# A change to a kernel

A Trainium2 kernel in raw Bass. Each change is traced through the code before it is run; then its result is given, and at the end why.

## The inputs

From the reference program:

~~~python
kernel_name = 'mk_seq_postln_d1_jaxref_r4_88f30e'
~~~

The reference program's inputs, by name, type and shape:

~~~text
L0_attn_x: float32 [16, 512, 256]
L0_attn_qkv_w: float32 [768, 256]
L0_attn_proj_w: float32 [256, 256]
L0_attn_proj_b: float32 [256]
L0_attn_slopes: float32 [16]
L0_ffn_routing_W: float32 [8, 256]
L0_ffn_expert_bias: float32 [8]
L0_ffn_sW1: float32 [256, 128]
L0_ffn_sb1: float32 [128]
L0_ffn_sW2: float32 [128, 256]
L0_ffn_sb2: float32 [256]
L0_ffn_rW1: float32 [8, 256, 128]
L0_ffn_rb1: float32 [8, 128]
L0_ffn_rW2: float32 [8, 128, 256]
L0_ffn_rb2: float32 [8, 256]
~~~

## The kernel

This version passes the check below. Parts that the changes do not touch are left out, as marked.

~~~python
from contextlib import ExitStack
import numpy as np
import concourse.bass as bass
from concourse import mybir
ALU = mybir.AluOpType
ACT = mybir.ActivationFunctionType
F32 = mybir.dt.float32
BF16 = mybir.dt.bfloat16
F16 = mybir.dt.float16
F32R = mybir.dt.float32r
U32 = mybir.dt.uint32
AX = mybir.AxisListType.X
NB, T, C = 16, 512, 256
H, D = 16, 16
E = 8
NC = NB * 32
# ... lines 17 to 41 left out
RANK = 77
PLACE = 77
SCATTER = (78, 82)
UP = (74, 75)
GATE = 77
DOWN = (87, 89)
BASE_OUT = 90
EXPS = 94
# ... lines 50 to 66 stand in the diff
BLOCK_OF = {32 * LAST_OF[g] + at + int(j * per): FIRST_BLOCK[g] + j
# ... lines 68 to 73 stand in the diff
        + [(("route", 0), ROUTE, ROUTE), (("logits", 0), LOGITS, LOGITS), (("rank", 0), RANK, RANK),
           (("up", 0), UP[0], UP[-1])])
BANKB = [(("downb", 0), DOWNB), (("upb", 0), UPB), (("turnb", 0), TURNB)]
def due(s, at):
    b, r = divmod(s - at, 32)
    return b if r == 0 and 0 <= b < NB else -1
def group_due(s, at):
    b = due(s, at)
    return LAST_OF.index(b) if b in LAST_OF else -1
def block_due(s, at):
# ... lines 84 to 93 stand in the diff
            G[job, n] = k, uses[k]
            left[k], uses[k] = (end - FIRST) * 1000 + len(G) % 1000 + 1, uses[k] + 1
    return G
def build(nc, A, out):
    with ExitStack() as ctx:
        _build(nc, ctx, A, out)
def _build(nc, ctx, A, out):
    def sb(name, shape, dt=F32):
        return ctx.enter_context(nc.sbuf_tensor(name, shape, dt))
# ... lines 103 to 106 left out
    def sem(name):
        return ctx.enter_context(nc.semaphore(name))
# ... lines 109 to 112 left out
    xT = [sb(f"xT{i}", [128, 2, T]) for i in range(2)]
    wqkv = sb("wqkv", [128, 2, 768])
    wp = sb("wp", [128, 4, C])
    w1 = sb("w1", [128, 2, 128])
    w2 = sb("w2", [128, C])
    wb = [sb(f"wb{i}", [128, 513]) for i in range(3)]
    rw = sb("rw", [128, 2, 32])
    b1 = sb("b1", [128, 1])
    ebb = sb("ebb", [128, 4, E])
    on2 = sb("on2", [128, 128])
    sb2 = sb("sb2", [128, C])
    rb2 = [sb(f"rb2_{i}", [128, C]) for i in range(3)]
# ... lines 125 to 139 left out
    pvs = sb("pvs", [128, 6, T])
    rb = sb("rb", [128, 2, T])
    sc = sb("sc", [128, 2, 16])
# ... lines 143 to 155 stand in the diff
    one = sb("one", [128, 2, 4, E])
    ones2 = sb("ones2", [128, 2, 4, E])
    rm = sb("rm", [128, 2, 4])
    top2 = sb("top2", [128, NB, 2, 4])
    sp = sb("sp", [128, 6, 8 * max(GROUPS)])
    wkey = sb("wkey", [128, 4, E])
    both = sb("both", [128, 4, E], BF16)
    before = sb("before", [128, 2, 128], BF16)
# ... lines 164 to 168 left out
    wts = sb("wts", [128, NB, 2, 4])
    tk = sb("tk", [128, JMAX + TMAX + E * E])
    tab = sb("tab", [128, len(GROUPS), 2 * JMAX], U32)
    th = sb("th", [128, T])
    zb = sb("zb", [128, T])
    hs = sb("hs", [128, T])
    xg = [sb(f"xg{i}", [128, 2, C]) for i in range(3)]
    xgT = [sb(f"xgT{i}", [128, 2, ROWS]) for i in range(2)]
# ... lines 177 to 182 stand in the diff
    pT = ps("pT", [128, 2, T])
    pV = ps("pV", [128, T])
    pG = [ps(f"pG{i}", [128, T]) for i in range(NG)]
    d_part = [dr(f"d_part{i}", [2, H, D, 2, T], F32) for i in range(2)]
    d_bias = [dr("d_qbias", [2 * NBOUND, H, T], F32), dr("d_kbias", [2 * NBOUND + 2, H, T], F32)]
    d_m = dr("d_m", [2, 4, 4, 2, 4, 32], F32)
    d_sum = [dr(f"d_sum{i}", [4, T], F32) for i in range(2)]
    d_x = [dr(f"d_x{g}", [E * REGION, C], F32) for g in range(2)]
    d_y = [dr(f"d_y{g}", [NBLOCKS[g] * ROWS, C], F32) for g in range(len(GROUPS))]
# ... lines 192 to 197 stand in the diff
    msk = lgT[:, :].bitcast(BF16)[:, 0:128].rearrange("p (a j) -> p a j", a=2)
    wide = max(JMAX * E, 8 * max(GROUPS) * (E - 1))
    tb = hs[:, 0:wide + 4 * E]
    tj = hs[:, wide + 4 * E:wide + 4 * E + 4 * JMAX].rearrange("p (k j) -> p k j", k=4)
    xsum = hs[:, T - 8 * max(GROUPS):T]
# ... lines 203 to 205 left out
    l_qkv, l_xT, l_rope, l_sl, l_pos, l_id, l_x, l_w = (
        sem(n) for n in ("l_qkv", "l_xT", "l_rope", "l_sl", "l_pos", "l_id", "l_x", "l_w"))
    b_w, p_w = sem("b_w"), sem("p_w")
    rb_w, rb_in = sem("rb_w"), sem("rb_in")
    rows_w, pad_w, base_w = sem("rows_w"), sem("pad_w"), sem("base_w")
    y_w, out_w = ([sem(f"{n}{i}") for i in range(2)] for n in ("y_w", "out_w"))
    gg_in, bs_in = ([sem(f"{n}{i}") for i in range(2)] for n in ("gg_in", "bs_in"))
    xg_in = [sem(f"xg_in{i}") for i in range(3)]
    wb_in = [sem(f"wb_in{i}") for i in range(3)]
    qk_in = [sem(f"qk_in{i}") for i in range(4)]
    m_w, m_in, sum_w, sum_in, rec_w, rec_in = (
        [sem(f"{n}{i}") for i in range(2)] for n in ("m_w", "m_in", "sum_w", "sum_in", "rec_w", "rec_in"))
    s_s, s_max, s_t, s_exp, s_pv, s_ev = (sem(n) for n in ("s_s", "s_max", "s_t", "s_exp", "s_pv", "s_ev"))
    g_full, g_free = ([sem(f"{n}{i}") for i in range(NG)] for n in ("g_full", "g_free"))
# ... lines 220 to 226 stand in the diff
    s_th, s_hs, s_thb, s_hb, s_add, s_o = (sem(n) for n in ("s_th", "s_hs", "s_thb", "s_hb", "s_add", "s_o"))
    G = bank_uses()
    SETS = 6
    GROUP_OF_BLOCK = [g for g, n in enumerate(NBLOCKS) for _ in range(n)]
    def R(i):
        return rr[:, i, :, :]
    def over(x):
        return x.rearrange("p (t a) -> p t a", a=1).broadcast_to([128, 4, E])
    def bk(job, i, b):
        return G[(job, i), b][0]
    def full(job, i, b):
        return G[(job, i), b][1] + 1
# ... lines 239 to 242 left out
    def _(e):
# ... lines 244 to 249 left out
        def load_xT(b):
            if b > 1:
                e.wait_ge(g_full[bk("qk", 3, b - 2)], full("qk", 3, b - 2))
                e.wait_ge(g_full[bk("v", 1, b - 2)], full("v", 1, b - 2))
            e.dma_start(xT[b % 2][:, :, :], A["xT"].rearrange("(c p) n -> p c n", p=128)[:, :, b * T:(b + 1) * T]
                        ).then_inc(l_xT, 16)
        def load_x(b):
            if b:
                e.wait_ge(s_x1, b)
            e.dma_start(z[:, :, :], A["x"][b].rearrange("(t p) c -> p t c", p=128)).then_inc(l_x, 16)
# ... lines 260 to 316 left out
        def base_out(b):
            for j in range(2):
                e.wait_ge(g_free[bk("down", j, b)], full("down", j, b))
            e.dma_start(d_base[b].rearrange("(t p) c -> p t c", p=128), x1[b % 2][:, :, :]).then_inc(base_w, 16)
        def load_block(q):
            g = GROUP_OF_BLOCK[q]
            j = q - FIRST_BLOCK[g]
            if j == 0:
                e.wait_ge(s_tab, g + 1)
                e.wait_ge(rows_w, 16 * 8 * (LAST_OF[g] + 1))
# ... lines 327 to 329 left out
            if q > 2:
                e.wait_ge(g_full[bk("turnb", 0, q - 3)], full("turnb", 0, q - 3))
            e.dma_start(xg[q % 3][:, :, :], d_x[g % 2][bass.ds(row, ROWS), :].rearrange("(p k) c -> p k c", k=2)
                        ).then_inc(xg_in[q % 3], 16)
            if q > 2:
                e.wait_ge(g_full[bk("downb", 0, q - 3)], full("downb", 0, q - 3))
            e.dma_start(wb[q % 3][:, :], A["wb"][bass.ds(wrow, 128), :]).then_inc(wb_in[q % 3], 16)
# ... lines 337 to 342 stand in the diff
            e.wait_ge(g_free[bk("downb", 0, q)], full("downb", 0, q))
            e.dma_start(d_y[g][j * ROWS:(j + 1) * ROWS, :].rearrange("(p k) c -> p k c", k=2), yb[q % 2][:, :, :]
                        ).then_inc(y_w[q % 2], 16)
        def base_in(b):
            e.wait_ge(base_w, 16 * (b + 1))
            if b > 1:
                e.wait_ge(out_w[b % 2], 16 * (b // 2))
            e.dma_start(bs[b % 2][:, :, :], d_base[b].rearrange("(t p) c -> p t c", p=128)).then_inc(bs_in[b % 2], 16)
        e.dma_start(wqkv[:, :, :], A["qkv_wT"].rearrange("(c p) n -> p c n", p=128)).then_inc(l_qkv, 16)
        load_xT(0)
        e.dma_start(rope[:, 0, :], A["k_cos"]).then_inc(l_rope, 16)
        e.dma_start(rope[:, 1, :], A["k_sin"]).then_inc(l_rope, 16)
        e.dma_start(idf[:, :], A["k_idf"]).then_inc(l_id, 16)
        load_x(0)
        e.dma_start(wp[:, :, :], A["wp"]).then_inc(l_w, 16)
        e.dma_start(w1[:, :, :], A["w1"]).then_inc(l_w, 16)
        e.dma_start(w2[:, :], A["w2"]).then_inc(l_w, 16)
        e.dma_start(rw[:, :, :], A["rwT"]).then_inc(l_w, 16)
        e.dma_start(b1[:, :], A["b1"]).then_inc(l_w, 16)
        e.dma_start(bias2[0][E:E + 1, :], A["sb2"].rearrange("(a c) -> a c", a=1)).then_inc(l_w, 16)
        for t in range(4):
            e.dma_start(ebb[:, t, :], A["eb"].rearrange("(a c) -> a c", a=1).broadcast_to([128, E])).then_inc(l_w, 16)
        e.dma_start(bias2[0][0:E, :], A["rb2"]).then_inc(l_w, 16)
        e.dma_start(wkey[:, :, :], A["k_key"]).then_inc(l_w, 16)
        e.dma_start(before[:, :, :], A["k_before"]).then_inc(l_w, 16)
        e.dma_start(run0[:, :], A["k_run"]).then_inc(l_w, 16)
        e.dma_start(tk[:, :], A["k_tk"]).then_inc(l_w, 16)
        e.dma_start(th[:, 0:128], A["k_on2"]).then_inc(l_w, 16)
# ... lines 371 to 373 left out
        for s in range(FIRST, LAST):
# ... lines 375 to 387 left out
            if s == PREP:
                e.wait_ge(s_rb, 2)
                e.wait_ge(s_zero, 1)
                for k in range(2):
                    e.dma_start(d_rb.rearrange("(x r) c -> r x c", r=128)[k], bias2[1 + k]).then_inc(rb_w, 16)
                e.wait_ge(rb_w, 32)
                e.dma_start(sb2[0:2, :], d_rb[E * 128:E * 128 + 2, :]).then_inc(rb_in, 16)
# ... lines 395 to 403 left out
            for i in range(4):
                if (b := due(s, QK[i][-1] + PARTS_OUT)) >= 0:
                    parts_out(b, i)
            if (g := (s - ASSEMBLE) // 8) >= 0 and (s - ASSEMBLE) % 8 == 0 and g < 4 * NB:
                assemble(g)
            if (b := due(s, XT_LOAD)) > 0:
# ... lines 410 to 424 stand in the diff
            g = s // 8
            e.wait_ge(qk_in[g % 4], group_in(g))
            if s == 0:
                e.wait_ge(s_slope, 4)
            if s >= NSP:
                e.wait_ge(s_max, s - NSP + 1)
# ... lines 431 to 435 left out
        def score_block(s, k, a):
            i, t, hh = (s // 4) % 8, 2 * (s % 2) + k, (s // 2) % 2
            r, c0 = slice(64 * hh, 64 * hh + 64), t * 128 + 64 * a
            last = e.matmul(pS[:, 2 * (s % NSP) + k, c0:c0 + 64], tri[r, a, :], mAB[r, 1, i, :], start=False, stop=(a == 1))
            if k == 1 and a == 1:
                last.then_inc(s_s, 1)
        def turned_wait(d):
            g = d // 8
            e.wait_ge(m_in[g % 2], 64 * (g // 2 + 1))
            if d > 0:
                e.wait_ge(s_exp, d)
# ... lines 447 to 451 left out
        def turned_block(d, k, a):
            kt, i, hh = 2 * (d // 4 % 2) + k, 2 * (d // 8 % 4) + d % 2, d // 2 % 2
            r, c0 = slice(64 * hh, 64 * hh + 64), kt * 128 + 64 * a
            last = e.matmul(pT[:, k, c0:c0 + 64], tri[r, 2 + a, :], mAB[r, 0, i, :], start=False, stop=(a == 1))
            if k == 1 and a == 1:
                last.then_inc(s_t, 1)
        def weighted_values(w, k):
            g, b = w // 2, w // 8
            if k == 0:
                e.wait_ge(s_exp, 4 * w + 4)
                e.wait_ge(g_free[bk("v", 1, b)], full("v", 1, b))
# ... lines 463 to 466 left out
            for hh in range(4):
                h = (g % 4) * 4 + hh
                last = e.matmul(pV[32 * hh:32 * hh + 17, :], vv[b % 2][:, kt, :, h], ee[:, w % 2, k, hh, :],
# ... lines 470 to 472 left out
        def bank(job, i, b):
            n = G[(job, i), b][1]
            if n:
                e.wait_ge(g_free[bk(job, i, b)], n)
            return pG[bk(job, i, b)]
        def qk(b, i, c):
# ... lines 479 to 485 left out
            last = e.matmul(pG[bk("qk", i, b)][:, :], wqkv[:, c, col:col + 128], xT[b % 2][:, c, :],
                            start=(c == 0), stop=(c == 1))
            if c == 1:
                last.then_inc(g_full[bk("qk", i, b)], 1)
        def v(b, j, t):
            if t == 0:
                bank("v", j, b)
            for c in range(2):
                last = e.matmul(pG[bk("v", j, b)][:, t * C:(t + 1) * C],
                                xT[b % 2][:, c, (2 * j + t) * 128:(2 * j + t + 1) * 128],
                                wqkv[:, c, 512:768], start=(c == 0), stop=(c == 1))
            if t == 1:
                last.then_inc(g_full[bk("v", j, b)], 1)
        def proj(b, j, n):
# ... lines 500 to 505 left out
            for g in (2 * (n % 2), 2 * (n % 2) + 1):
                last = e.matmul(pG[bk("proj", j, b)][:, t * C:(t + 1) * C],
                                pvs[:, (4 * b + g) % SETS, (2 * j + t) * 128:(2 * j + t + 1) * 128],
                                wp[:, g, :], start=(g == 0), stop=(g == 3))
            if n == 3:
                last.then_inc(g_full[bk("proj", j, b)], 1)
        def turn(b, c):
            p = bank("turn", c, b)
            e.wait_ge(s_x1, b + 1)
            if b == 0:
                e.wait_ge(l_id, 16)
            for t in range(4):
                last = e.transpose(p[:, t * 128:t * 128 + 128], x1[b % 2][:, t, c * 128:c * 128 + 128], idf[:, :])
            last.then_inc(g_full[bk("turn", c, b)], 1)
        def route(b):
            p = bank("route", 0, b)
            for c in range(2):
# ... lines 523 to 529 stand in the diff
            p = bank("logits", 0, b)
            e.wait_ge(g_free[bk("route", 0, b)], full("route", 0, b))
            e.transpose(p[:, 0:128], lgT[:, :], idf[:, :]).then_inc(g_full[bk("logits", 0, b)], 1)
        def rank(b):
            p = bank("rank", 0, b)
# ... lines 535 to 540 left out
            for t in range(4):
                last = e.matmul(p[:, 32:40], before[:, 1, :], both[:, t, :], start=False, stop=(t == 3),
                                skip_group_check=True)
            last.then_inc(g_full[bk("rank", 0, b)], 1)
        def up(b, c):
            if c == 0:
# ... lines 547 to 553 stand in the diff
            p = bank("down", j, b)
            e.wait_ge(s_hs, b + 1)
            if b == 0:
                e.wait_ge(s_w2, 1)
                e.wait_ge(rb_in, 16)
            for k in range(2):
                t = 2 * j + k
                e.matmul(p[:, k * C:(k + 1) * C], hs[:, t * 128:t * 128 + 128], w2[:, :], start=True, stop=False)
                last = e.matmul(p[:, k * C:(k + 1) * C], on2[:, :].bitcast(F32R), sb2[:, :].bitcast(F32R),
                                start=False, stop=True)
            last.then_inc(g_full[bk("down", j, b)], 1)
        def turn_block(q):
            p = bank("turnb", 0, q)
            e.wait_ge(xg_in[q % 3], 16 * (q // 3 + 1))
            for k in range(2):
                for c in range(2):
                    c0 = c * ROWS + k * 128
                    last = e.transpose(p[:, c0:c0 + 128], xg[q % 3][:, k, c * 128:c * 128 + 128], idf[:, :])
            last.then_inc(g_full[bk("turnb", 0, q)], 1)
        def up_block(q):
            p = bank("upb", 0, q)
            e.wait_ge(g_free[bk("turnb", 0, q)], full("turnb", 0, q))
            e.wait_ge(wb_in[q % 3], 32 * (q // 3 + 1))
            for c in range(2):
                last = e.matmul(p[:, 0:ROWS], wb[q % 3][:, c * 128:c * 128 + 128], xgT[q % 2][:, c, :],
                                start=(c == 0), stop=(c == 1))
            last.then_inc(g_full[bk("upb", 0, q)], 1)
        def down_block(q):
            p = bank("downb", 0, q)
            e.wait_ge(s_hb, q + 1)
            for k in range(2):
                e.matmul(p[:, k * C:(k + 1) * C], zbb[q % 2][:, k * 128:k * 128 + 128], wb[q % 3][:, 256:512],
                         start=True, stop=False)
# ... lines 587 to 592 stand in the diff
                score_wait(s)
            if 0 <= d < NC:
                turned_wait(d)
            for k in range(2):
                if 0 <= s < NC:
# ... lines 598 to 606 left out
        for s in range(FIRST, LAST):
# ... lines 608 to 627 left out
            for c in range(2):
                if (b := due(s, TURN[c])) >= 0:
                    turn(b, c)
            if (b := due(s, ROUTE)) >= 0:
# ... lines 632 to 642 stand in the diff
                up_block(q)
            if (q := block_due(s, TURNB)) >= 0:
                turn_block(q)
    @block.vector
    def _(e):
        links = 0
        def link(ins):
            nonlocal links
            links += 1
            ins.then_inc(s_link, 1)
        def linked():
            e.wait_ge(s_link, links)
        def row_max(s):
            g, j, t = s // 8, (s // 2) % 4, 2 * (s % 2)
            e.wait_ge(s_s, s + 1)
            e.tensor_reduce(negm[:, g % 2, j, t:t + 2], pS[:, 2 * (s % NSP):2 * (s % NSP) + 2, :], AX, ALU.max, negate=True).then_inc(s_max, 1)
        def m_split(g):
            i = g % 2
            e.wait_ge(s_max, 8 * g + 8)
# ... lines 662 to 673 left out
        def scale_att(g):
            e.wait_ge(rec_in[g % 2], 64 * (g // 2 + 1))
            e.tensor_tensor(pvs[:, g % SETS, :], pvs[:, g % SETS, :], rb[:, g % 2, :], ALU.mult).then_inc(s_att, 1)
        def shuffle(b, i):
            e.wait_ge(g_free[bk("qk", i, b)], full("qk", i, b))
# ... lines 679 to 695 left out
        def residual(b, j):
            zz = z[:, 2 * j:2 * j + 2, :].rearrange("p t c -> p (t c)")
            e.wait_ge(l_x, 16 * (b + 1))
            e.wait_ge(g_full[bk("proj", j, b)], full("proj", j, b))
            e.tensor_tensor(zz, pG[bk("proj", j, b)][:, :], zz, ALU.add).then_inc(g_free[bk("proj", j, b)], 1)
            e.wait_ge(g_free[bk("proj", j, b)], full("proj", j, b))
            for t in (2 * j, 2 * j + 1):
                link(e.bn_stats(st[:, 0, t, :], z[:, t, :]))
        def variances(n, k):
            linked()
            for t in range(4):
                link(e.bn_aggr(mv[:, k, t, :], st[:, k, t, :]))
            linked()
            if n:
                e.wait_ge(s_pow[k], n)
            link(e.tensor_scalar(nm[:, k, :], mv[:, k, :, 0], -1.0, None, ALU.mult))
            linked()
            e.tensor_scalar(ve[:, k, :], mv[:, k, :, 1], EPS, None, ALU.add).then_inc(s_ve[k], 1)
        def logits(b):
            p = pG[bk("logits", 0, b)]
            e.wait_ge(g_full[bk("logits", 0, b)], full("logits", 0, b))
            e.tensor_tensor(R(0), p[:, 0:128].rearrange("p (t e) -> p t e", t=4)[:, :, 0:E], ebb[:, :, :],
                            ALU.add).then_inc(g_free[bk("logits", 0, b)], 1)
            e.wait_ge(g_free[bk("logits", 0, b)], full("logits", 0, b))
        def top(b, n):
            if n == 1:
                linked()
            link(e.tensor_reduce(top2[:, b, n, :], R(n), AX, ALU.max))
            linked()
            link(e.tensor_tensor(R(2), R(n), over(top2[:, b, n, :]), ALU.is_equal))
            linked()
            link(e.tensor_tensor(R(3), R(2), wkey[:, :, :], ALU.mult))
# ... lines 728 to 734 stand in the diff
            if n == 0:
                link(e.scalar_tensor_tensor(R(1), one[:, 0, :, :], -1e30, R(0), ALU.mult, ALU.add))
            else:
                e.tensor_tensor(both[:, :, :], one[:, 0, :, :], one[:, 1, :, :], ALU.add).then_inc(s_both, 1)
        def placed(b):
            p = pG[bk("rank", 0, b)]
            first = run0 if b == 0 or GROUP_OF[b] != GROUP_OF[b - 1] else run
            e.wait_ge(g_full[bk("rank", 0, b)], full("rank", 0, b))
# ... lines 743 to 745 left out
            e.tensor_tensor(run[:, :], p[:, 32:40], first[:, :], ALU.add).then_inc(g_free[bk("rank", 0, b)], 1)
# ... lines 747 to 752 left out
            if b > 1:
                e.wait_ge(rows_w, 16 * 8 * (b - 1))
            e.tensor_copy(pos[:, b % 2, :, :], place[:, b, :, :]).then_inc(s_pos, 1)
        def table(g):
# ... lines 757 to 763 left out
            at, row, ex = (tj[:, k, 0:J] for k in range(3))
            e.wait_ge(g_free[bk("rank", 0, LAST_OF[g])], full("rank", 0, LAST_OF[g]))
            e.wait_ge(g_full[bk("down", 1, LAST_OF[g] - 1)], full("down", 1, LAST_OF[g] - 1))
# ... lines 767 to 792 left out
            e.tensor_tensor(tab[:, g, 0:J], at, row, ALU.add).then_inc(s_tab, 1)
            b0, N = LAST_OF[g] + 1 - GROUPS[g], 8 * GROUPS[g]
# ... lines 795 to 800 left out
            link(e.tensor_tensor(by, by, step.rearrange("p (a e) -> p a e", a=1).broadcast_to([128, N, E - 1]), ALU.mult))
            linked()
            link(e.tensor_reduce(sum_, by, AX, ALU.add))
            linked()
# ... lines 805 to 820 stand in the diff
                linked()
                link(e.reciprocal(S(1), S(0)))
                linked()
                link(e.tensor_scalar(S(0), chosen(g), 0.0, None, ALU.max))
                link(e.tensor_tensor(S(3), S(2), S(1), ALU.mult))
# ... lines 826 to 829 left out
            for n in ((15, 13), (11, 9, 7, 5, 3))[part]:
                linked()
                link(e.scalar_tensor_tensor(S(5), S(5), 1.0 / n, S(4), ALU.add, ALU.mult))
            if part == 1:
                linked()
                link(e.scalar_tensor_tensor(S(5), S(5), 1.0, S(3), ALU.add, ALU.mult))
                linked()
# ... lines 837 to 843 stand in the diff
            e.scalar_tensor_tensor(hs[:, :], th[:, :], 1.0, zb[:, :], ALU.add, ALU.mult).then_inc(s_hs, 1)
# ... lines 845 to 851 stand in the diff
            e.scalar_tensor_tensor(zbb[q % 2][:, :], thb[q % 2][:, :], 1.0, zbb[q % 2][:, :], ALU.add, ALU.mult
                                   ).then_inc(s_hb, 1)
        def add_experts(b, t):
            k = 4 * b + t
            x_ = bs[b % 2][:, t, :]
            if t == 0:
                e.wait_ge(s_act, GROUP_OF[b] + 1)
                e.wait_ge(bs_in[b % 2], 16 * (b // 2 + 1))
            e.wait_ge(gg_in[k % 2], 32 * (k // 2 + 1))
            link(e.scalar_tensor_tensor(x_, gg[:, k % 2, 0, :], wts[:, b, 0, t:t + 1], x_, ALU.mult, ALU.add))
            linked()
# ... lines 863 to 874 stand in the diff
        e.memset(halves[:, :], 0.5).then_inc(s_set, 1)
        def P(n):
            return slp[:, n, :]
        e.wait_ge(l_sl, 48)
        link(e.tensor_scalar(P(0), sl[:, :], 32.0, None, ALU.mult))
# ... lines 880 to 896 left out
        for c in range(2):
            q_ = wqkv[:, c, 0:256].rearrange("p (h d) -> p h d", h=H)
            last = e.tensor_tensor(q_, q_, P(5).rearrange("p (h a) -> p h a", a=1).broadcast_to([128, H, D]), ALU.mult)
        last.then_inc(s_qscale, 1)
# ... lines 901 to 906 left out
        e.tensor_scalar(bpos[:, 21:28, :], bpos[:, 21:28, :], slc[:, 0:1], None, ALU.mult).then_inc(s_bias, 1)
        for half_ in range(2):
            r = slice(64 * half_, 64 * half_ + 64)
            c_ = slp[r, 2, :].rearrange("p (i c a) -> p c i a", c=2, a=1)[:, half_].broadcast_to([64, 8, 64])
            for k in range(2):
                m_ = msk[r, k, :].rearrange("p (a j) -> p a j", a=1).broadcast_to([64, 8, 64])
                e.tensor_tensor(mAB[r, k, :, :], m_, c_, ALU.mult).then_inc(s_slope, 1)
        for s in range(FIRST, LAST):
# ... lines 915 to 926 left out
            if (b := due(s, VAR1)) >= 0:
                variances(b, 0)
            if (b := due(s, LOGITS_ADD)) >= 0:
                logits(b)
# ... lines 931 to 937 stand in the diff
            for g in range(4):
                if (b := due(s, EVAC + RECIP + 8 * g)) >= 0:
                    reciprocals(4 * b + g)
                if (b := due(s, EVAC + SCALE + 8 * g)) >= 0:
# ... lines 942 to 952 left out
            if (b := due(s, GATE)) >= 0:
                gate(b)
            for t in range(4):
                if (b := final_due(s, ADD[t])) >= 0:
# ... lines 957 to 962 stand in the diff
                link(e.tensor_scalar(bias2[0][0:E, :], bias2[0][0:E, :], 2.0, None, ALU.mult))
                linked()
                e.tensor_copy(on2[:, :].bitcast(F32R), th[:, 0:128])
# ... lines 966 to 969 left out
    def _(e):
        def exps(d):
# ... lines 972 to 978 left out
            e.activation(ee[:, w % 2, :, j, :], pT[:, :, :], ACT.Exp, scale=slp[:, 6, h:h + 1]).then_inc(s_exp, 1)
        def evacuate(g):
            e.wait_ge(s_pv, 2 * g + 2)
            if g >= SETS:
                e.wait_ge(g_full[bk("proj", 1, (g - SETS) // 4)], full("proj", 1, (g - SETS) // 4))
            e.copy(pvs[:, g % SETS, :], pV[:, :]).then_inc(s_ev, 1)
        def qk(b, i):
            e.wait_ge(g_full[bk("qk", i, b)], full("qk", i, b))
            if 4 * b + i:
                e.wait_ge(s_part, 4 * b + i)
            e.copy(raw[:, :], pG[bk("qk", i, b)][:, :]).then_inc(g_free[bk("qk", i, b)], 1)
        def v(b, j):
            e.wait_ge(g_full[bk("v", j, b)], full("v", j, b))
            if b == 0:
                e.wait_ge(s_set, 1)
            if b > 1:
                e.wait_ge(s_pv, 8 * (b - 1))
            e.copy(vv[b % 2][:, 2 * j:2 * j + 2, 0:D, :].rearrange("p k d h -> p k h d"),
# ... lines 997 to 1005 stand in the diff
        def norm1(b):
            e.wait_ge(s_pow[0], b + 1)
            if b > 1:
                e.wait_ge(base_w, 16 * (b - 1))
            for t in range(4):
                last = e.activation(x1[b % 2][:, t, :], z[:, t, :], ACT.Identity, bias=off[:, 0, t:t + 1],
                                    scale=rs[:, 0, t:t + 1])
            last.then_inc(s_x1, 1)
        def norm2(b):
            e.wait_ge(s_pow[1], b + 1)
            for t in range(4):
                last = e.activation(bs[b % 2][:, t, :], bs[b % 2][:, t, :], ACT.Identity, bias=off[:, 1, t:t + 1],
                                    scale=rs[:, 1, t:t + 1])
            last.then_inc(s_o, 1)
        def up(b):
            e.wait_ge(g_full[bk("up", 0, b)], full("up", 0, b))
            if b > 0:
                e.wait_ge(s_hs, b)
# ... lines 1024 to 1029 stand in the diff
                e.wait_ge(g_full[bk("upb", 0, q - 2)], full("upb", 0, q - 2))
            e.copy(xgT[q % 2][:, :, :].rearrange("p c r -> p (c r)"), pG[bk("turnb", 0, q)][:, :]
                   ).then_inc(g_free[bk("turnb", 0, q)], 1)
        def up_block(q):
            e.wait_ge(g_full[bk("upb", 0, q)], full("upb", 0, q))
            if q > 1:
                e.wait_ge(g_full[bk("downb", 0, q - 2)], full("downb", 0, q - 2))
            e.activation(zbb[q % 2][:, :], pG[bk("upb", 0, q)][:, 0:ROWS], ACT.Identity, bias=wb[q % 3][:, 512:513]
                         ).then_inc(g_free[bk("upb", 0, q)], 1)
            e.wait_ge(g_free[bk("upb", 0, q)], full("upb", 0, q))
            e.activation(thb[q % 2][:, :], zbb[q % 2][:, :], ACT.Tanh, scale=0.5).then_inc(s_thb, 1)
        def down_block(q):
            e.wait_ge(g_full[bk("downb", 0, q)], full("downb", 0, q))
            if q > 1:
                e.wait_ge(y_w[q % 2], 16 * (q // 2))
            e.mul(yb[q % 2][:, :, :].rearrange("p k c -> p (k c)"), pG[bk("downb", 0, q)][:, :], 0.5
                  ).then_inc(g_free[bk("downb", 0, q)], 1)
        e.dma_start(sl[:, :], A["slopes"].rearrange("(a h) -> a h", a=1).broadcast_to([128, H])).then_inc(l_sl, 16)
        e.dma_start(tri[:, :, :], A["k_tri"]).then_inc(l_sl, 16)
        e.dma_start(msk, A["k_msk"]).then_inc(l_sl, 16)
        e.dma_start(hot, A["k_hot"]).then_inc(l_pos, 16)
        e.dma_start(bpos, A["k_pos"]).then_inc(l_pos, 16)
        for s in range(FIRST, LAST):
# ... lines 1053 to 1063 left out
            for c in range(2):
                if (b := due(s, TURN[c])) >= 0:
                    turn(b, c)
            if (b := due(s, ROUTE)) >= 0:
                route(b)
            if (b := due(s, NORM1)) >= 0:
# ... lines 1070 to 1080 stand in the diff
                up_block(q)
            if (q := block_due(s, TURNB)) >= 0:
                turn_block(q)
    @block.gpsimd
    def _(e):
        steps = 4
        def rotate(n, k):
            r = steps * (n - 4)
            if k == 0:
                e.wait_ge(s_sh, n + 1)
                e.tensor_tensor(raw[:, :], raw[:, :], rope[:, 0, :], ALU.mult).then_inc(s_rope, 1)
            if k == 1:
                e.tensor_tensor(sh[:, :], sh[:, :], rope[:, 1, :], ALU.mult).then_inc(s_rope, 1)
            if k == 2:
                e.wait_ge(s_rope, r + 2)
                e.tensor_tensor(raw[:, :], raw[:, :], sh[:, :], ALU.add).then_inc(s_rope, 1)
# ... lines 1097 to 1100 left out
            if k == 4:
                e.wait_ge(s_rope, r + 4)
                e.tensor_tensor(parts[:, 1, :].bitcast(F32R), raw[:, :], parts[:, 0, :], ALU.subtract).then_inc(s_part, 1)
        rsts = [0]
# ... lines 1105 to 1111 stand in the diff
            e.tensor_tensor(off[:, k, :], nm[:, k, :], rs[:, k, :], ALU.mult).then_inc(s_pow[k], 1)
        def scatter(b, n):
            g = GROUP_OF[b]
            if n == 0:
                e.wait_ge(s_x1, b + 1)
# ... lines 1117 to 1120 left out
            for t in range(4):
                e.indirect_dma_start(d_x[g % 2], bass.IndirectOffsetOnAxis(pos[:, b % 2, n, t:t + 1], 0),
                                     x1[b % 2][:, t, :], None).then_inc(rows_w, 16)
# ... lines 1124 to 1130 left out
            for n in range(2):
                e.indirect_dma_start(gg[:, k % 2, n, :], None, d_y[g],
                                     bass.IndirectOffsetOnAxis(posy[:, b, n, t:t + 1], 0)).then_inc(gg_in[k % 2], 16)
        for s in range(FIRST, LAST):
# ... lines 1135 to 1146 stand in the diff
                    gather(b, t)
            for i in range(4):
                for k in range(5):
                    if (b := due(s, QK[i][-1] + ROPE[k])) > 0:
# ... lines 1151 to 1156 stand in the diff
    t = {}
    inv = (f(1.0) / (f(10000.0) ** (np.arange(0, D, 2, dtype=f) / f(D)))).astype(f)
    fr = (np.arange(T, dtype=f)[:, None] * inv[None, :]).astype(f)
    row = np.arange(128) % D
    t["k_cos"] = np.ascontiguousarray(np.cos(fr).astype(f)[:, row % 8].T)
# ... lines 1162 to 1187 left out
def kernel(**inputs):
# ... lines 1189 to 1200 left out
    w1 = i["L0_ffn_rW1"].reshape(E, 2, 128, 128).transpose(0, 2, 1, 3).reshape(E, 128, 256)
    a["wb"] = np.concatenate([w1, i["L0_ffn_rW2"], i["L0_ffn_rb1"][:, :, None]], 2).reshape(E * 128, 513)
    rw = np.zeros((128, 2, 32), np.float32)
# ... lines 1204 to 1219 left out
~~~

## The check

Each version is built for the chip and then run in the instruction-level simulator with its race detector on. The run must end, and the outputs must be finite and agree with the reference within bounds. A version can fail by a data race, a semaphore race, a deadlock, NaN or inf, wrong values, a read of memory that it has not written, or a refusal by the build. The simulator fills memory that was never written with NaN and refuses most reads of bytes that still belong to an earlier tile.

## Change 1, to the kernel above

~~~diff
--- before.py
+++ after.py
@@ -50,17 +50,23 @@
 SOFTPLUS = (96, 98)
 POW = 100
 LOADB, TURNB, UPB, GATEB, DOWNB, STOREB = -5, 0, 1, 2, 3, 4
-GROUPS = (3, 4, 4, 3, 2)
-BLOCKS_AT = ((92, 6.5), (92, 5.5), (92, 4), (92, 3), (92, 2))
-FINALS_AT = ((224, 30), (226, 20), (192, 8), (158, 5), (132, 4))
+GROUPS = (4, 5, 5)
+BLOCKS_AT = ((92, 5.5), (92, 5), (92, 1.5))
+FINALS_AT = ((236, 20), (238, 8), (140, 5))
+DENSE = 2
+DENSE_AT = ((102, 2), (102, 2))
+GATED, DOWND = 1, 2
+WEIGHTS, VAR3, NORM3, OUTD = -1, 17, 18, 19
 BASE_IN, ADD, VAR2, NORM2, OUT = -4, (0, 1, 2, 3), 3, 4, 5
 PREP, PADS = 1, 40
 NSP, NG = 1, 3
-FIRST, LAST = -36, NC + 150
+FIRST, LAST = -36, NC + 200
+SPARSE = NB - DENSE
 ROWS = 256
 REGION = ROWS + 512 * max(GROUPS)
-GROUP_OF = [g for g, n in enumerate(GROUPS) for _ in range(n)]
-LAST_OF = [sum(GROUPS[:g + 1]) - 1 for g in range(len(GROUPS))]
+ALL_GROUPS = GROUPS + (1,) * DENSE
+GROUP_OF = [g for g, n in enumerate(ALL_GROUPS) for _ in range(n)]
+LAST_OF = [sum(ALL_GROUPS[:g + 1]) - 1 for g in range(len(ALL_GROUPS))]
 NBLOCKS = [4 * n + E - 1 for n in GROUPS]
 FIRST_BLOCK = [sum(NBLOCKS[:g]) for g in range(len(GROUPS) + 1)]
 JMAX, TMAX = max(NBLOCKS), 2 * max(GROUPS)
@@ -68,6 +74,7 @@
             for g, (at, per) in enumerate(BLOCKS_AT) for j in range(NBLOCKS[g])}
 FINAL_OF = {32 * LAST_OF[g] + at + int(k * per): LAST_OF[g] + 1 - GROUPS[g] + k
             for g, (at, per) in enumerate(FINALS_AT) for k in range(GROUPS[g])}
+DENSE_OF = {32 * (SPARSE + k) + at + x * per: E * k + x for k, (at, per) in enumerate(DENSE_AT) for x in range(E)}
 BANK = ([(("down", j), DOWN[j], DOWN[j]) for j in range(2)] + [(("qk", i), QK[i][0], QK[i][-1]) for i in range(4)]
         + [(("v", j), V[j][0], V[j][-1]) for j in range(2)] + [(("proj", j), PROJ[j][0], PROJ[j][-1]) for j in range(2)]
         + [(("turn", c), TURN[c], TURN[c]) for c in range(2)]
@@ -84,10 +91,16 @@
     return BLOCK_OF.get(s - at, -1)
 def final_due(s, at):
     return FINAL_OF.get(s - at, -1)
+def dense_due(s, at):
+    return DENSE_OF.get(s - at, -1)
+def last_due(s, at):
+    return next((k for k in range(DENSE) if s == 32 * (SPARSE + k) + DENSE_AT[k][0] + at), -1)
 def bank_uses():
     left, uses, G = [0] * NG, [0] * NG, {}
     for s in range(FIRST, LAST):
-        order = [(job, due(s, at), s + end - at) for job, at, end in BANK if due(s, at) >= 0]
+        order = [(job, due(s, at), s + end - at) for job, at, end in BANK
+                 if 0 <= due(s, at) < (SPARSE if job[0] == "rank" else NB)]
+        order += [(("upd", 0), dense_due(s, 0), s)] if dense_due(s, 0) >= 0 else []
         order += [(job, block_due(s, at), s) for job, at in BANKB if block_due(s, at) >= 0]
         for job, n, end in order:
             k = left.index(min(left))
@@ -143,13 +156,13 @@
     scr = sb("scr", [128, 2, 16])
     z = sb("z", [128, 4, C])
     x1 = [sb(f"x1_{i}", [128, 4, C]) for i in range(2)]
-    x1T = sb("x1T", [128, 2, T])
-    st = sb("st", [128, 2, 4, 6])
-    mv = sb("mv", [128, 2, 4, 2])
-    nm = sb("nm", [128, 2, 4])
-    off = sb("off", [128, 2, 4])
-    ve = sb("ve", [128, 2, 4])
-    rs = sb("rs", [128, 2, 4])
+    x1T = [sb(f"x1T{i}", [128, 2, T]) for i in range(2)]
+    st = sb("st", [128, 3, 4, 6])
+    mv = sb("mv", [128, 3, 4, 2])
+    nm = sb("nm", [128, 3, 4])
+    off = sb("off", [128, 3, 4])
+    ve = sb("ve", [128, 3, 4])
+    rs = sb("rs", [128, 3, 4])
     halves = sb("halves", [128, 8 * max(GROUPS)])
     minus = sb("minus", [128, 4])
     rr = sb("rr", [128, 5, 4, E])
@@ -177,6 +190,9 @@
     thb = [sb(f"thb{i}", [128, ROWS]) for i in range(2)]
     zbb = [sb(f"zbb{i}", [128, ROWS]) for i in range(2)]
     yb = [sb(f"yb{i}", [128, 2, C]) for i in range(2)]
+    wbd = [sb(f"wbd{i}", [128, 513]) for i in range(2)]
+    rbd = [sb(f"rbd{i}", [128, C]) for i in range(2)]
+    comb = sb("comb", [128, 2, DENSE, 4, E])
     gg = sb("gg", [128, 2, 2, C])
     bs = [sb(f"bs{i}", [128, 4, C]) for i in range(2)]
     pS = ps("pS", [128, 2 * NSP, T])
@@ -192,6 +208,7 @@
     d_rb = dr("d_rb", [(E + 1) * 128, C], F32)
     d_base = dr("d_base", [NB, T, C], F32)
     d_rec = [dr(f"d_rec{i}", [4, T], F32) for i in range(2)]
+    zbd, thd = ([xT[i][:, k, :] for i in range(2)] for k in range(2))
     bias2 = [yb[0][0:E + 1, 0, :], yb[0][0:E + 1, 1, :], yb[1][0:E + 1, 0, :]]
     hot = ee[:, 0, 1, 0, 0:H]
     bpos = ee[:, 0, 0, :, :].rearrange("p a t -> p (a t)")[:, 0:30 * 64].rearrange("p (r e) -> p r e", e=64)
@@ -220,7 +237,10 @@
     s_link, s_set, s_bias, s_slope, s_qscale, s_w2, s_rb, s_rst, s_zero = (
         sem(n) for n in ("s_link", "s_set", "s_bias", "s_slope", "s_qscale", "s_w2", "s_rb", "s_rst", "s_zero"))
     s_mT, s_sh, s_rec, s_att, s_rope, s_part = (sem(n) for n in ("s_mT", "s_sh", "s_rec", "s_att", "s_rope", "s_part"))
-    s_ve, s_pow = ([sem(f"{n}{i}") for i in range(2)] for n in ("s_ve", "s_pow"))
+    s_ve, s_pow = ([sem(f"{n}{i}") for i in range(3)] for n in ("s_ve", "s_pow"))
+    s_thd, s_hd, s_yd, s_acc, s_comb, s_od, out_d = (
+        sem(n) for n in ("s_thd", "s_hd", "s_yd", "s_acc", "s_comb", "s_od", "out_d"))
+    wbd_in = [sem(f"wbd_in{i}") for i in range(2)]
     s_x1 = sem("s_x1")
     s_lg, s_u, s_sp, s_act, s_both, s_pos, s_tab, s_posy = (
         sem(n) for n in ("s_lg", "s_u", "s_sp", "s_act", "s_both", "s_pos", "s_tab", "s_posy"))
@@ -337,6 +357,15 @@
             if q == 0:
                 e.wait_ge(rb_w, 32)
             e.dma_start(rb2[q % 3][0:2, :], d_rb[bass.ds(wrow, 2), :]).then_inc(wb_in[q % 3], 16)
+        def load_expert(n):
+            x = n % E
+            if n > 1:
+                e.wait_ge(s_yd, n - 1)
+            else:
+                e.wait_ge(rb_w, 32)
+                e.wait_ge(s_zero, 1)
+            e.dma_start(wbd[n % 2][:, :], A["wb"][x * 128:x * 128 + 128, :]).then_inc(wbd_in[n % 2], 16)
+            e.dma_start(rbd[n % 2][0:2, :], d_rb[x * 128:x * 128 + 2, :]).then_inc(wbd_in[n % 2], 16)
         def store_block(q):
             g = GROUP_OF_BLOCK[q]
             j = q - FIRST_BLOCK[g]
@@ -410,15 +439,22 @@
                 load_xT(b)
             if (b := due(s, X_LOAD)) > 0:
                 load_x(b)
-            if (b := due(s, BASE_OUT)) >= 0:
+            if 0 <= (b := due(s, BASE_OUT)) < SPARSE:
                 base_out(b)
+            if (n := dense_due(s, -4)) >= 0:
+                load_expert(n)
+            if (k := last_due(s, OUTD)) >= 0:
+                e.wait_ge(s_od, k + 1)
+                e.dma_start(out[SPARSE + k].rearrange("(t p) c -> p t c", p=128), x1[(SPARSE + k) % 2][:, :, :]
+                            ).then_inc(out_d, 16)
             if (b := final_due(s, BASE_IN)) >= 0:
                 base_in(b)
             if (b := final_due(s, OUT)) >= 0:
                 e.wait_ge(s_o, b + 1)
                 e.dma_start(out[b].rearrange("(t p) c -> p t c", p=128), bs[b % 2][:, :, :]).then_inc(out_w[b % 2], 16)
         for i in range(2):
-            e.wait_ge(out_w[i], 16 * NB // 2)
+            e.wait_ge(out_w[i], 16 * ((SPARSE + 1 - i) // 2))
+        e.wait_ge(out_d, 16 * DENSE)
     @block.tensor
     def _(e):
         def score_wait(s):
@@ -523,7 +559,7 @@
                 e.wait_ge(g_free[bk("turn", c, b)], full("turn", c, b))
             for c in range(2):
                 for t in range(4):
-                    last = e.matmul(p[32 * t:32 * t + 32, 0:128], rw[:, c, :], x1T[:, c, t * 128:t * 128 + 128],
+                    last = e.matmul(p[32 * t:32 * t + 32, 0:128], rw[:, c, :], x1T[b % 2][:, c, t * 128:t * 128 + 128],
                                     start=(c == 0), stop=(c == 1))
             last.then_inc(g_full[bk("route", 0, b)], 1)
         def logits(b):
@@ -547,7 +583,7 @@
                 bank("up", 0, b)
                 for i in range(2):
                     e.wait_ge(g_free[bk("turn", i, b)], full("turn", i, b))
-            last = e.matmul(pG[bk("up", 0, b)][:, :], w1[:, c, :], x1T[:, c, :], start=(c == 0), stop=(c == 1))
+            last = e.matmul(pG[bk("up", 0, b)][:, :], w1[:, c, :], x1T[b % 2][:, c, :], start=(c == 0), stop=(c == 1))
             if c == 1:
                 last.then_inc(g_full[bk("up", 0, b)], 1)
         def down(b, j):
@@ -587,6 +623,28 @@
                 last = e.matmul(p[:, k * C:(k + 1) * C], on2[:, :].bitcast(F32R), rb2[q % 3][:, :].bitcast(F32R),
                                 start=False, stop=True)
             last.then_inc(g_full[bk("downb", 0, q)], 1)
+        def up_expert(n):
+            b = SPARSE + n // E
+            p = bank("upd", 0, n)
+            e.wait_ge(wbd_in[n % 2], 32 * (n // 2 + 1))
+            if n % E == 0:
+                for i in range(2):
+                    e.wait_ge(g_free[bk("turn", i, b)], full("turn", i, b))
+            for c in range(2):
+                last = e.matmul(p[:, :], wbd[n % 2][:, c * 128:c * 128 + 128], x1T[b % 2][:, c, :],
+                                start=(c == 0), stop=(c == 1))
+            last.then_inc(g_full[bk("upd", 0, n)], 1)
+        def down_expert(n):
+            e.wait_ge(s_hd, n + 1)
+            if n < 2:
+                e.wait_ge((s_max, s_exp)[n], NC)
+            else:
+                e.wait_ge(s_acc, n - 1)
+            for t in range(4):
+                p = (pS, pT)[n % 2][:, t // 2, (t % 2) * C:(t % 2) * C + C]
+                e.matmul(p, zbd[n % 2][:, t * 128:t * 128 + 128], wbd[n % 2][:, 256:512], start=True, stop=False)
+                last = e.matmul(p, on2[:, :].bitcast(F32R), rbd[n % 2][:, :].bitcast(F32R), start=False, stop=True)
+            last.then_inc(s_yd, 1)
         def pair(s):
             d = s - LAG
             if 0 <= s < NC:
@@ -632,11 +690,15 @@
                 route(b)
             if (b := due(s, LOGITS)) >= 0:
                 logits(b)
-            if (b := due(s, RANK)) >= 0:
+            if 0 <= (b := due(s, RANK)) < SPARSE:
                 rank(b)
             for c in range(2):
                 if (b := due(s, UP[c])) >= 0:
                     up(b, c)
+            if (n := dense_due(s, 0)) >= 0:
+                up_expert(n)
+            if (n := dense_due(s, DOWND)) >= 0:
+                down_expert(n)
             if (q := block_due(s, DOWNB)) >= 0:
                 down_block(q)
             if (q := block_due(s, UPB)) >= 0:
@@ -728,7 +790,7 @@
             linked()
             link(e.tensor_reduce(rm[:, n, :], R(3), AX, ALU.max))
             linked()
-            if n == 0 and b > 0:
+            if n == 0 and 0 < b <= SPARSE:
                 e.wait_ge(g_full[bk("rank", 0, b - 1)], full("rank", 0, b - 1))
             link(e.tensor_tensor(one[:, n, :, :], R(3), over(rm[:, n, :]), ALU.is_equal))
             linked()
@@ -805,16 +867,16 @@
             e.scalar_tensor_tensor(posy[:, b0:b0 + GROUPS[g], :, :].rearrange("p b n t -> p (b n t)"), of, move[:, 0:1], sum_,
                                    ALU.subtract, ALU.subtract).then_inc(s_posy, 1)
         def chosen(g):
-            b0 = LAST_OF[g] + 1 - GROUPS[g]
-            return top2[:, b0:b0 + GROUPS[g], :, :].rearrange("p b n t -> p (b n t)")
+            b0 = LAST_OF[g] + 1 - ALL_GROUPS[g]
+            return top2[:, b0:b0 + ALL_GROUPS[g], :, :].rearrange("p b n t -> p (b n t)")
         def exponents(g):
-            N = 8 * GROUPS[g]
+            N = 8 * ALL_GROUPS[g]
             link(e.tensor_scalar(sp[:, 0, 0:N], chosen(g), -1.0, None, ALU.mult))
             linked()
             e.tensor_tensor(sp[:, 1, 0:N], chosen(g), sp[:, 0, 0:N], ALU.min).then_inc(s_lg, 1)
         def softplus(g, part):
             def S(i):
-                return sp[:, i, 0:8 * GROUPS[g]]
+                return sp[:, i, 0:8 * ALL_GROUPS[g]]
             if part == 0:
                 e.wait_ge(s_u, g + 1)
                 link(e.tensor_scalar(S(0), S(2), 2.0, None, ALU.add))
@@ -837,7 +899,7 @@
                 e.scalar_tensor_tensor(S(5), S(5), 2.0, S(0), ALU.mult, ALU.add).then_inc(s_sp, 1)
         def gate(b):
             e.wait_ge(s_th, b + 1)
-            if b in LAST_OF:
+            if b < SPARSE and b in LAST_OF:
                 e.wait_ge(s_posy, GROUP_OF[b] + 1)
             if b > 0:
                 e.wait_ge(g_full[bk("down", 1, b - 1)], full("down", 1, b - 1))
@@ -845,7 +907,8 @@
         def base(b, j):
             xx = x1[b % 2][:, 2 * j:2 * j + 2, :].rearrange("p t c -> p (t c)")
             e.wait_ge(g_full[bk("down", j, b)], full("down", j, b))
-            e.wait_ge(rows_w, 16 * 8 * (b + 1))
+            if b < SPARSE:
+                e.wait_ge(rows_w, 16 * 8 * (b + 1))
             e.tensor_tensor(xx, pG[bk("down", j, b)][:, :], xx, ALU.add).then_inc(g_free[bk("down", j, b)], 1)
         def gate_block(q):
             e.wait_ge(s_thb, q + 1)
@@ -863,12 +926,41 @@
             e.scalar_tensor_tensor(x_, gg[:, k % 2, 1, :], wts[:, b, 1, t:t + 1], x_, ALU.mult, ALU.add).then_inc(s_add, 1)
             e.wait_ge(s_add, k + 1)
             link(e.bn_stats(st[:, 1, t, :], x_))
+        def combine(k):
+            b = SPARSE + k
+            e.wait_ge(s_act, GROUP_OF[b] + 1)
+            for n in range(2):
+                link(e.scalar_tensor_tensor(comb[:, n, k, :, :], one[:, n, :, :], 0.5, over(wts[:, b, n, :]), ALU.mult, ALU.mult))
+            linked()
+            link(e.tensor_tensor(comb[:, 0, k, :, :], comb[:, 0, k, :, :], comb[:, 1, k, :, :], ALU.add))
+        def gate_expert(n):
+            e.wait_ge(s_thd, n + 1)
+            e.scalar_tensor_tensor(zbd[n % 2], thd[n % 2], 1.0, zbd[n % 2], ALU.add, ALU.mult).then_inc(s_hd, 1)
+        def add_expert(n):
+            k, x = divmod(n, E)
+            b = SPARSE + k
+            if x == 0:
+                linked()
+                for j in range(2):
+                    e.wait_ge(g_free[bk("down", j, b)], full("down", j, b))
+            elif n > 0:
+                e.wait_ge(s_acc, n)
+            e.wait_ge(s_yd, n + 1)
+            for t in range(4):
+                x_ = x1[b % 2][:, t, :]
+                last = e.scalar_tensor_tensor(x_, (pS, pT)[n % 2][:, t // 2, (t % 2) * C:(t % 2) * C + C],
+                                              comb[:, 0, k, t, x:x + 1], x_, ALU.mult, ALU.add)
+            last.then_inc(s_acc, 1)
+            if x == E - 1:
+                e.wait_ge(s_acc, n + 1)
+                for t in range(4):
+                    link(e.bn_stats(st[:, 2, t, :], x1[b % 2][:, t, :]))
         for i in range(2):
             e.memset(vv[i][:, :, D, :], 1.0)
         e.memset(pV[:, :], 0.0)
         link(e.memset(zb[:, 0:C], 0.0))
         linked()
-        for x in (*rb2, sb2):
+        for x in (*rb2, *rbd, sb2):
             last = e.tensor_copy(x[:, :].bitcast(F32R), zb[:, 0:C])
         last.then_inc(s_zero, 1)
         e.memset(minus[:, :], -0.5)
@@ -931,7 +1023,7 @@
             for n in range(2):
                 if (b := due(s, TOP2[n])) >= 0:
                     top(b, n)
-            if (b := due(s, PLACE)) >= 0:
+            if 0 <= (b := due(s, PLACE)) < SPARSE:
                 placed(b)
                 if b in LAST_OF:
                     table(GROUP_OF[b])
@@ -957,6 +1049,14 @@
                     add_experts(b, t)
             if (b := final_due(s, VAR2)) >= 0:
                 variances(b, 1)
+            if (k := last_due(s, WEIGHTS)) >= 0:
+                combine(k)
+            if (n := dense_due(s, GATED)) >= 0:
+                gate_expert(n)
+            if (n := dense_due(s, DOWND)) >= 0:
+                add_expert(n)
+            if (k := last_due(s, VAR3)) >= 0:
+                variances(k, 2)
             if s == PREP:
                 e.wait_ge(l_w, 256)
                 e.tensor_scalar(w2[:, :], w2[:, :], 0.5, None, ALU.mult).then_inc(s_w2, 1)
@@ -997,9 +1097,9 @@
                    pG[bk("v", j, b)][:, :].rearrange("p (k h d) -> p k h d", k=2, h=H)).then_inc(g_free[bk("v", j, b)], 1)
         def turn(b, c):
             e.wait_ge(g_full[bk("turn", c, b)], full("turn", c, b))
-            if b > 0:
-                e.wait_ge(g_full[bk("up", 0, b - 1)], full("up", 0, b - 1))
-            e.copy(x1T[:, c, :], pG[bk("turn", c, b)][:, :]).then_inc(g_free[bk("turn", c, b)], 1)
+            if b > 1:
+                e.wait_ge(g_full[bk("up", 0, b - 2)], full("up", 0, b - 2))
+            e.copy(x1T[b % 2][:, c, :], pG[bk("turn", c, b)][:, :]).then_inc(g_free[bk("turn", c, b)], 1)
         def route(b):
             e.wait_ge(g_full[bk("route", 0, b)], full("route", 0, b))
             e.copy(lgT[:, :], pG[bk("route", 0, b)][:, 0:128]).then_inc(g_free[bk("route", 0, b)], 1)
@@ -1024,6 +1124,23 @@
             e.activation(zb[:, :], pG[bk("up", 0, b)][:, :], ACT.Identity, bias=b1[:, 0:1]).then_inc(g_free[bk("up", 0, b)], 1)
             e.wait_ge(g_free[bk("up", 0, b)], full("up", 0, b))
             e.activation(th[:, :], zb[:, :], ACT.Tanh, scale=0.5).then_inc(s_th, 1)
+        def norm3(k):
+            e.wait_ge(s_pow[2], k + 1)
+            x_ = x1[(SPARSE + k) % 2]
+            for t in range(4):
+                last = e.activation(x_[:, t, :], x_[:, t, :], ACT.Identity, bias=off[:, 2, t:t + 1], scale=rs[:, 2, t:t + 1])
+            last.then_inc(s_od, 1)
+        def up_expert(n):
+            e.wait_ge(g_full[bk("upd", 0, n)], full("upd", 0, n))
+            if n > 1:
+                e.wait_ge(s_yd, n - 1)
+            else:
+                e.wait_ge(g_full[bk("qk", 3, NB - 1)], full("qk", 3, NB - 1))
+                e.wait_ge(g_full[bk("v", 1, NB - 1)], full("v", 1, NB - 1))
+            e.activation(zbd[n % 2], pG[bk("upd", 0, n)][:, :], ACT.Identity, bias=wbd[n % 2][:, 512:513]
+                         ).then_inc(g_free[bk("upd", 0, n)], 1)
+            e.wait_ge(g_free[bk("upd", 0, n)], full("upd", 0, n))
+            e.activation(thd[n % 2], zbd[n % 2], ACT.Tanh, scale=0.5).then_inc(s_thd, 1)
         def turn_block(q):
             e.wait_ge(g_full[bk("turnb", 0, q)], full("turnb", 0, q))
             if q > 1:
@@ -1070,11 +1187,15 @@
                 norm1(b)
             if (g := group_due(s, EXPS)) >= 0:
                 e.wait_ge(s_lg, g + 1)
-                e.activation(sp[:, 2, 0:8 * GROUPS[g]], sp[:, 1, 0:8 * GROUPS[g]], ACT.Exp).then_inc(s_u, 1)
+                e.activation(sp[:, 2, 0:8 * ALL_GROUPS[g]], sp[:, 1, 0:8 * ALL_GROUPS[g]], ACT.Exp).then_inc(s_u, 1)
             if (b := final_due(s, NORM2)) >= 0:
                 norm2(b)
             if (b := due(s, UP[1])) >= 0:
                 up(b)
+            if (n := dense_due(s, 0)) >= 0:
+                up_expert(n)
+            if (k := last_due(s, NORM3)) >= 0:
+                norm3(k)
             if (q := block_due(s, DOWNB)) >= 0:
                 down_block(q)
             if (q := block_due(s, UPB)) >= 0:
@@ -1105,7 +1226,7 @@
         def rstd(b, k):
             e.wait_ge(s_ve[k], b + 1)
             if b:
-                e.wait_ge((s_x1, s_o)[k], b)
+                e.wait_ge((s_x1, s_o, s_od)[k], b)
             e.tensor_tensor(rs[:, k, :], ve[:, k, :], minus[:, :], ALU.pow).then_inc(s_rst, 1)
             rsts[0] += 1
             e.wait_ge(s_rst, rsts[0])
@@ -1135,12 +1256,12 @@
             if (b := due(s, VAR1)) >= 0:
                 rstd(b, 0)
             for n in range(2):
-                if (b := due(s, SCATTER[n])) >= 0:
+                if 0 <= (b := due(s, SCATTER[n])) < SPARSE:
                     scatter(b, n)
             if (g := group_due(s, POW)) >= 0:
-                b0, N = LAST_OF[g] + 1 - GROUPS[g], 8 * GROUPS[g]
+                b0, N = LAST_OF[g] + 1 - ALL_GROUPS[g], 8 * ALL_GROUPS[g]
                 e.wait_ge(s_sp, g + 1)
-                e.tensor_tensor(wts[:, b0:b0 + GROUPS[g], :, :].rearrange("p b n t -> p (b n t)"), sp[:, 5, 0:N],
+                e.tensor_tensor(wts[:, b0:b0 + ALL_GROUPS[g], :, :].rearrange("p b n t -> p (b n t)"), sp[:, 5, 0:N],
                                 halves[:, 0:N], ALU.pow).then_inc(s_act, 1)
             for t in range(4):
                 if (b := final_due(s, ADD[t])) >= 0:
@@ -1151,6 +1272,8 @@
                         rotate(4 * b + i, k)
             if (b := final_due(s, VAR2)) >= 0:
                 rstd(b, 1)
+            if (k := last_due(s, VAR3)) >= 0:
+                rstd(k, 2)
 def tables():
     bf = mybir.dt.np(BF16)
     f = np.float32
~~~

### Trace

1. Hunks in diff order.
- Constants: `GROUPS` (4,5,5), `DENSE` 2, `SPARSE` 14, `ALL_GROUPS` (4,5,5,1,1), `LAST_OF` [3,8,13,14,15], `NBLOCKS` [23,27,27]. New block, final and dense timetables.
- `bank_uses`: "rank" only for b<14, new job "upd".
- Buffers: `x1T` doubled, statistics get a third plane, new `wbd`, `rbd`, `comb`. `zbd`/`thd` alias `xT`.
- Semaphores: third `s_ve`/`s_pow`, then `s_thd, s_hd, s_yd, s_acc, s_comb, s_od, out_d, wbd_in`.
- Sync: `load_expert`, dense output, fewer `base_out`, new final counts.
- Tensor: `x1T[b % 2]`, `up_expert`, `down_expert` into `pS`/`pT`, fewer `rank`.
- Vector: group sizes, `gate`/`base` guards, `combine`, `gate_expert`, `add_expert`, `rbd` zeroing.
- Scalar: `turn` waits on up(b-2), `up_expert`, `norm3`. GpSimd: guards, `rstd(k, 2)`.

2. Timetable. Blocks start at 188..309, 348..478 and 508..547. Finals start at 332..392, 494..526 and 556..576. Dense experts start at 550,552..564 and 582..596. No dictionary keys collide. The last dense output is at 582+19=601, below `LAST`=712. Group 2 reuses `d_x[0]` from step 9*32+78=366, and group 0's last load is at 304. The scatter's own guard is in left-out lines.

3. Does the table scratch in `hs` overlap itself? `wide` = max(27*8, 8*5*7) = 280. `tb` is 0:312, `tj` is 312:420, and `xsum` is 472:512. They are disjoint.

4. Output counts. Blocks 0..13 give seven stores per parity. `16 * ((SPARSE + 1 - i) // 2)` is 112 for i=0 and 112 for i=1. `out_d` gets 2*16=32, as waited. `base_in(11)` at 562 waits for `out_w[1]` ≥ 80, whose fifth increment is the store of b=9 at 561. The order holds.

5. `x1T` doubling. `turn(b)` waits for g_full of up(b-2). `up(b-2)` and `route(b-2)` read the same half, and the Trainium skill's TensorE page says matmuls complete in program order, so both reads are over. Did the old wait on up(b-1) also protect `lgT`? `route(b)` on scalar waits for g_full of route(b), which the PE issues after logits(b-1) has read `lgT`. That closes it. No block after 14 or 15 overwrites the halves the experts read.

6. Expert loads. For n<2 `load_expert` waits for `rb_w` 32 and `s_zero` 1. The zeroing loop includes `*rbd` and its increment is on the last copy, so rows 2..127 are zero and rows 0..1 come later. For n=2, `s_yd`≥1 means down_expert(0) has finished. The bias column was read by scalar before that through `s_thd` and `s_hd`. `wbd_in` for n=15 needs 32*8=256; eight odd loads of 32 give it. A slot's two loads are never mixed with the next pair, because the next pair waits for `s_yd`.

7. Can the load stall the sync queue in a cycle? Load n=2 sits at 550 and waits for the PE at 552. That needs vector gate at 551 and scalar at 550. The block loads ended at 542; scalar `down_block` of q=76 at 550 needs the store of q=74 at 548. Base input for b=9 is at sync 552, behind load n=3, which waits for PE 554; vector first wants that input at 556. No cycle appears. The attention DMAs' exact steps are left out, but they feed proj(15), which precedes turn, and up(15) is at 554.

8. `xT` alias. `up_expert(0)` and `(1)` wait for g_full of qk(3,15) and v(1,15), the same events that free `xT` for `load_xT`. For n=2, `s_yd`≥1 covers PE's read of `zbd[0]` and, through `s_hd`, vector's read of `thd[0]`. `gate_expert` waits for `s_thd`, incremented after both activations. The generator gives plane 0 to `zbd` and plane 1 to `thd`.

9. PSUM. `pS` is two banks, `pT` two; each half-bank expert output finishes its pair of matmuls before the next `start=True`, so clearing bits does no harm. n=0 waits for `s_max` 512, after the final `row_max` reads. n=1 waits for `s_exp` 512, after the last `exps` read. Is exps(511) reachable before PE step 554? proj(15) needs it, and up(15) at 554 depends on that through turn. So it is. n=2 waits for `s_acc` 1, which add_expert(0) raises on its last read; n=15 waits for 14.

10. Pipeline for a middle expert, n=3 at 556: PE `up_expert(3)`, then `down_expert(2)`. Scalar up_expert(3) needs `s_yd` 2, from down_expert(1) at 554. down_expert(2) needs `s_hd` 3, from vector at 555, and `s_acc` 1, from 552. Everything looks backward. Banks: "upd" is allocated after `BANK` jobs and before block jobs, which matches PE's `up`, `up_expert`, `down_block`. Scalar's loop body also has `up` first, then the expert. Step constants of qk, v and proj are left out, so full occupancy of three banks cannot be recounted; around 550..566 those qk and v jobs are over.

11. Gate weights. POW for b=14 is at 548, `combine(0)` at 549 waits for `s_act` 4. Then `one` must still hold b=14: step 549 is offset 69 of b=15. `TOP2` is left out; logits must follow turn and route, and placing happens at 77, so an offset above 69 fits, but is not printed. The two products are linked, then added, and add_expert at x=0 calls `linked()`. The factor 0.5 matches the block path's `e.mul(..., 0.5)`.

12. `sp` reuse with groups now 32 steps apart. GpSimd reads plane 5 for group 2 at 516; vector writes it for group 3 at 544. variances(8,1) at 529 waits for `s_pow[1]`≥8, incremented by GpSimd at 521, after POW in its stream. That chain would rest on stream order. `rstd` waits `s_rst`, but not POW's increment. The cores each go through their instructions in turn and an instruction completes when all eight have signalled, so completion of the later one implies each core finished its share of the earlier. For group 4 at 576, `combine(0)` waited for `s_act` 4 directly.

13. `both` and rank. top(14,0) waits for rank(13) since 14<=`SPARSE`; block 15 has no rank reader before it. Every printed "rank" key used is below 14; `table` runs only for groups 0..2. `gate(13)` still waits for `s_posy` 3, `gate(14)` need not.

14. `x1`. base(b) for b≥14 drops `rows_w`, with no scatter issued. add_expert(0) and (8) wait for both g_free of down; within a block each n waits for `s_acc` n. `bn_stats` waits for n+1; `variances` starts with `linked()`. `rstd(1,2)` waits for `s_od` 1, then norm3 raises 2 and the store waits for it. norm1(15) waits for `base_w` 16*14, met by base_out(13).

15. Legality. The vector accumulate has one PSUM input, one SBUF input and a [128,1] scalar. No GpSimd operand is in PSUM. SBUF grows by about 11 KiB per partition, mainly `x1T`, `wbd` and `rbd`; hidden allocations prevent a total. Semaphores grow by eleven.

16. No printed line breaks an order or count. The riskiest new access is the experts' write into `pS` and `pT`, closed by `e.wait_ge((s_max, s_exp)[n], NC)` and `e.wait_ge(s_acc, n - 1)`. What remains is the unseen `TOP2` offset, bank occupancy and the space total. The forecast is a pass.

Verdict before the run: it passes the check (chance of passing: 74 in 100).

### Result

The version passed the check.

## Why change 1 passed

A near version failed with a data race:

~~~text
RaceCondition: Single-core race (core 0)
READ(x1T) without proper synchronization with prior op WRITE(x1T) which is Activation instruction #1167, but this READ is only synchronized with Activation instructions through #1166.
Prior Instruction I-25697 : ACT TensorCopy wait:S[g_full1]>=146 out=[dt.float32@x1T_set:[[1024, 128], [1, 512]]] in=[dt.float32@pG2_set:[[512, 128], [1, 512]]]  update:S[g_free2]++1
Current Instruction I-17998 :  PE Matmult wait:S[wbd_in1]>=32 out=[dt.float32@pG1_set:[[512, 128], [1, 512]]] in=[dt.float32@x1T_set:[[1024, 128], [1, 512]], dt.float32@wbd1_set:[[513, 128], [1, 128]]] start_tensor_calc=True stop_tensor_calc=False tile_size=(128, 128) tile_position=(0, 0) 
~~~

From that version to this one (the hunks that bear on the fault; one other is left out):

~~~diff
--- before.py
+++ after.py
@@ -157,5 +157,5 @@
     z = sb("z", [128, 4, C])
     x1 = [sb(f"x1_{i}", [128, 4, C]) for i in range(2)]
-    x1T = sb("x1T", [128, 2, T])
+    x1T = [sb(f"x1T{i}", [128, 2, T]) for i in range(2)]
     st = sb("st", [128, 3, 4, 6])
     mv = sb("mv", [128, 3, 4, 2])
@@ -560,5 +560,5 @@
             for c in range(2):
                 for t in range(4):
-                    last = e.matmul(p[32 * t:32 * t + 32, 0:128], rw[:, c, :], x1T[:, c, t * 128:t * 128 + 128],
+                    last = e.matmul(p[32 * t:32 * t + 32, 0:128], rw[:, c, :], x1T[b % 2][:, c, t * 128:t * 128 + 128],
                                     start=(c == 0), stop=(c == 1))
             last.then_inc(g_full[bk("route", 0, b)], 1)
@@ -584,5 +584,5 @@
                 for i in range(2):
                     e.wait_ge(g_free[bk("turn", i, b)], full("turn", i, b))
-            last = e.matmul(pG[bk("up", 0, b)][:, :], w1[:, c, :], x1T[:, c, :], start=(c == 0), stop=(c == 1))
+            last = e.matmul(pG[bk("up", 0, b)][:, :], w1[:, c, :], x1T[b % 2][:, c, :], start=(c == 0), stop=(c == 1))
             if c == 1:
                 last.then_inc(g_full[bk("up", 0, b)], 1)
@@ -632,5 +632,5 @@
                     e.wait_ge(g_free[bk("turn", i, b)], full("turn", i, b))
             for c in range(2):
-                last = e.matmul(p[:, :], wbd[n % 2][:, c * 128:c * 128 + 128], x1T[:, c, :],
+                last = e.matmul(p[:, :], wbd[n % 2][:, c * 128:c * 128 + 128], x1T[b % 2][:, c, :],
                                 start=(c == 0), stop=(c == 1))
             last.then_inc(g_full[bk("upd", 0, n)], 1)
@@ -1098,7 +1098,7 @@
         def turn(b, c):
             e.wait_ge(g_full[bk("turn", c, b)], full("turn", c, b))
-            if b > 0:
-                e.wait_ge(g_full[bk("up", 0, b - 1)], full("up", 0, b - 1))
-            e.copy(x1T[:, c, :], pG[bk("turn", c, b)][:, :]).then_inc(g_free[bk("turn", c, b)], 1)
+            if b > 1:
+                e.wait_ge(g_full[bk("up", 0, b - 2)], full("up", 0, b - 2))
+            e.copy(x1T[b % 2][:, c, :], pG[bk("turn", c, b)][:, :]).then_inc(g_free[bk("turn", c, b)], 1)
         def route(b):
             e.wait_ge(g_full[bk("route", 0, b)], full("route", 0, b))
~~~

The place that could break is the input of the experts. `up_expert` reads block 14's transposed rows from step 550 to 564, while `up(15, ·)` runs at 554 and 555 and `turn(15, ·)` must come before it. Nothing in `turn(15, ·)` waits for the "upd" matmuls of `up_expert(1)` to `up_expert(7)`. What keeps it right is `x1T[b % 2]`: block 14 sits in half 0, `turn(15)` writes half 1, and no later `turn` touches half 0. The remaining reuse is covered by the wait on `up(b - 2)`, since route and up of that block are the half's only readers.

The near version had one `x1T`, and `turn(b)` waited only for `up(b - 1)`. Its message shows that pair: Matmult I-17998 waits `wbd_in1`>=32 and has start True, stop False, so it is `up_expert(1)` with c=0. The write I-25697 is an ACT copy from a full [1, 512] bank, waiting `g_full2`>=146; it is likely `turn(15, 0)`. PE was ordered only through #1166, the write is #1167. Even with order, the expert would read block 15's rows in place of block 14's; that is not run.

The deciding rule is from code and message: a buffer still read by a later job needs its own slot or a wait that covers that reader. The same race on a chip would be real, since the Trainium skill says engines are synchronised only by semaphores.

The trace in hindsight. The forecast was right. Step 5 decided it: "No block after 14 or 15 overwrites the halves the experts read", together with the wait on `up(b - 2)`. It states this briefly, without setting `turn(15)` against the experts of block 14, and step 16 ranks `pS` and `pT` as riskier.

Steps 2, 4, 7, 12 and 15 recount correctly. Step 10 relied on unseen qk and v offsets, step 11 on the unseen `TOP2`, step 9 partly on unseen lag and proj steps, step 15 on an unseen space total. Step 12 inferred GpSimd completion from per-core order. The pass settles fit, bank use and these orders for the checker only.

To carry over. When a new job keeps reading a buffer beyond the reader its overwriter waits for, place the next block's write among the new reads and check for a separate slot or a wait on the last new reader.
